# A change to a kernel

A Trainium2 kernel in raw Bass. Each change is traced through the code before it is run; then its result is given, and at the end why.

## The inputs

From the reference program:

~~~python
kernel_name = 'mk_gnn_ffn_d1_gnn_r8_933d51'
~~~

The reference program's inputs, by name, type and shape:

~~~text
x: float32 [1250, 512]
src: int32 [20000]
dst: int32 [20000]
L0_gnn_W_self: float32 [512, 512]
L0_gnn_W_neigh: float32 [512, 512]
L0_gnn_b: float32 [512]
L0_ffn_w_gate: float32 [1408, 512]
L0_ffn_w_up: float32 [1408, 512]
L0_ffn_w_down: float32 [512, 1408]
~~~

## The kernel

This version passes the check below. Parts that the changes do not touch are left out, as marked.

~~~python
from contextlib import ExitStack
import concourse.bass as bass
from concourse import mybir
F32 = mybir.dt.float32
F32R = mybir.dt.float32r
BF16 = mybir.dt.bfloat16
U16 = mybir.dt.uint16
I32 = mybir.dt.int32
ALU = mybir.AluOpType
ACT = mybir.ActivationFunctionType
P = 128
WIN = 50
ROUND = 12582912.0
LN_EPS = 1e-5
NORM_EPS = 1e-12
Q_EPS = 1e-5
SLOPE = 0.01
def gnn_ffn(nc, x, src, dst, w_self, w_neigh, bias, w_gate, w_up, w_down, out):
    N, D = x.shape
    E = src.shape[0]
    F = w_gate.shape[0]
    TP = 125
    NT = N // TP
    KD = D // P
    NF = F // P
    NC = -(-E // P)
    NCP = 160
    EPD = E // N
    SC = 5
    NB = 1 + NC // SC
    LASTB = N - WIN
    WINS = [(0, 14), (4, 22), (11, 31), (18, 40), (24, 50)]
    WINS_0 = [(0, 14), (4, 30)]
    WINS_N = [(8, 31), (17, 38), (26, 45), (35, 50), (45, 50)]
    HOTW = NT * max(b - a for a, b in WINS)
    assert (N, D, E, F) == (TP * NT, 512, EPD * N, 1408) and NC == 157 == 2 + SC * (NB - 1) and NT * WIN <= 512
    HOT = 7
    RW = 4 * P
    RAWS = 4
    DEG = [(0, 3), (3, 6), (6, NT)]
    DEG_SLOT = [36, 57]
    DEG_BLOCKS = [11, 20]
    CHECK, FLAG = 20, 27
    DEG_COL = 500
    TQ = 126
    CT = [(0, 3), (3, 6), (6, NT)]
    CW = 512
# ... lines 48 to 58 left out
    def place(name, shape, dt, region, offset=0):
        return nc.alloc_sbuf_tensor_at(name, shape, dt, offset=at[region] + offset)
    def small(name, shape, dt):
        width = {F32: 4, F32R: 4, I32: 4, BF16: 2, U16: 2}[dt]
        for n in shape[1:]:
            width *= n
        o = used["small"]
        used["small"] = o + -(-width // 32) * 32
        assert used["small"] <= 13184, 0
        return place(name, shape, dt, "small", o)
# ... lines 69 to 77 left out
    SB, SBS = 8, 3
    hot_src = place("hot_src", [P, SBS, SB, P], BF16, "tq_d")
    MAGS = 2
# ... lines 81 to 109 left out
    u_acc = place("u_acc", [P, 2, CW], F32, "y", 10 * CW * 4)
# ... lines 111 to 115 left out
    d_one = place("d_one", [P, 2, 2, CW], F32, "a", 38656)
# ... lines 117 to 130 left out
    flag = small("flag", [P, 1], I32)
    bias_b = small("bias_b", [P, D], F32)
    absum = small("absum", [P, 132], F32)
    nscale = small("nscale", [P, 132], F32)
# ... lines 135 to 152 left out
    with ExitStack() as ctx:
        bank = [ctx.enter_context(nc.psum_tensor(f"bank{i}", [P, 512], F32)) for i in range(8)]
        def bf(i):
            return bank[i][:, :].bitcast(BF16)
        def sem(name):
            return ctx.enter_context(nc.semaphore(name))
        const_done = sem("const_done")
        edges_in = sem("edges_in")
        LN_GROUPS = [(0, 1), (1, 2), (2, 4), (4, NT)]
        x_in = [sem(f"x_in{a}") for a, _ in LN_GROUPS]
        w_neigh_in = sem("w_neigh_in")
        w_self_in = sem("w_self_in")
        bias_in = sem("bias_in")
        raw_in = [sem(f"raw_in{i}") for i in range(RAWS)]
        out_done = sem("out_done")
        prep = sem("prep")
        edges_T = sem("edges_T")
        bn_done = sem("bn_done")
        stats = sem("stats")
        root = sem("root")
        rstd = sem("rstd")
        normed = sem("normed")
        xn_T = sem("xn_T")
        xnT_done = sem("xnT_done")
        y_ready = sem("y_ready")
        z_ready = sem("z_ready")
        yhi_done = sem("yhi_done")
        ylo_done = sem("ylo_done")
        z_out = sem("z_out")
        src_wide = sem("src_wide")
        hot_made = sem("hot_made")
        hot_used = sem("hot_used")
        zeroed = sem("zeroed")
        rows_set = sem("rows_set")
        checked = sem("checked")
        joined = sem("joined")
        block_done = sem("block_done")
        block_out = sem("block_out")
        abs_done = sem("abs_done")
        scales = sem("scales")
        nscales = sem("nscales")
        ternary = sem("ternary")
        SLOTS = 8 * NT
        FIRST = 6
        def chunks_in(slot):
            def upto(s):
                return 0 if s < FIRST else min(NC, -(-NC * (s - FIRST + 1) // (SLOTS - FIRST)))
            return range(upto(slot - 1), upto(slot))
        first_chunk = [0] + [2 + SC * (k - 1) for k in range(1, NB)]
        last_chunk = [c - 1 for c in first_chunk[1:]] + [NC - 1]
        def window(c):
            k = max(k for k in range(NB) if first_chunk[k] <= c)
            return k, *(WINS_0 if k == 0 else WINS_N if k == NB - 1 else WINS)[c - first_chunk[k]]
        def chunk_used(c):
            k = window(c)[0]
            return (block_done, k + 1) if c == last_chunk[k] else (hot_used, c + 1 - k)
        def blocks_ending(slot):
            return [k for k in range(NB) if last_chunk[k] in chunks_in(slot)]
# ... lines 211 to 222 left out
        JOBS = len(job_load)
        load_end = [sum(n for _, n in loads[:l + 1]) for l in range(len(loads))]
        assert JOBS == 3 * NF * KD
        def tq_of(j):
            if j < 2 * NF * KD:
                return tq_gu[:, j // KD, (j % KD) * P:(j % KD + 1) * P]
            o, f = down_order[j - 2 * NF * KD]
            return tq_d[:, o, f * P:(f + 1) * P]
        def raw_of(j):
            l, i = job_load[j]
            return raw[:, l % RAWS, i * P:(i + 1) * P]
        def mag_of(j):
            l, i = job_load[j]
            return (mag_early if l < LOADS1 else mag_late)[:, l % MAGS, i * P:(i + 1) * P]
        LOADS1 = 2 * NF + 3
        JOBS1 = load_end[LOADS1 - 1]
        def jobs_in(slot, lag):
            def upto(s):
                return max(0, min(JOBS1, -(-JOBS1 * (s - lag + 1) // (SLOTS - 16))))
            return range(upto(slot - 1), upto(slot))
        GB, GC = 50, 32
        GK, GQ = N // GB, NCP // GC
# ... lines 245 to 265 left out
        def x1_bank(t):
            return bank[t % 2 if t < 7 else 7]
        xhi_done = sem("xhi_done")
        xlo_done = sem("xlo_done")
        NL = len(loads) - LOADS1
        def down_jobs(n):
            lo, hi = (LOADS1 + max(0, min(NL, 3 * i // 2)) for i in (n, n + 1))
            return range(load_end[lo - 1], load_end[hi - 1])
        UNITS = [(0, 0), (0, 1), (1, 0), (1, 1), (0, 2), (1, 2)]
        UNITS += [(f, c) for f in range(2, NF - 3) for c in range(3)] + [(f, c) for c in (2, 0, 1) for f in range(NF - 3, NF)]
        NU = len(UNITS)
        assert NU == 3 * NF and CT[2][1] * TQ <= CW + CT[2][0] * TQ
        unit = {fc: u for u, fc in enumerate(UNITS)}
        first_of = [min(unit[f, c] for c in range(3)) for f in range(NF)]
        last_of = [max(unit[f, c] for c in range(3)) for f in range(NF)]
        LAG = 3
        TURN = ["G0", "U0", "D1", "G1", "U1", "D2", "G2", "U2", "D3", "G3", "U3", "D0"]
        def by_act(u, what):
            if what == "O":
                return u in (6, 8, 0, 1)
            return what in ("G0", "U0") or what in ("D1", "D3")[:2 if u < NU - 1 else 0]
        def width(u):
            a, b = CT[UNITS[u][1]]
            return (b - a) * TQ
        def before(u):
            f, c = UNITS[u]
            return unit.get((f - 1, c))
        turn_of = {}
        pieces = []
        FINAL = [unit[NF - 1, c] for c in (2, 0, 1)]
        for n in range(NU + LAG):
            for what in TURN:
                u = n - LAG if what[0] == "D" else n
                if 0 <= u < NU:
                    pieces.append((u, what))
                    turn_of[u, what] = n
            for u in FINAL:
                if n == {FINAL[0]: FINAL[0] + LAG + 1, FINAL[1]: NU + LAG - 2, FINAL[2]: NU + LAG - 1}[u]:
                    for t in range(*CT[UNITS[u][1]]):
                        pieces.append((t, "O"))
                        turn_of[t, "O"] = n
        index = {p: i for i, p in enumerate(pieces)}
        RING = [2, 6, 1, 0, 4, 3, 5]
        added = {}
        for p in pieces:
            if by_act(*p) and (p[1] == "O" or p[1][0] == "D" and UNITS[p[0]][0]):
                added[p] = len(added) + 1
        out_of = {t: v for v in FINAL for t in range(*CT[UNITS[v][1]])}
        stage = {}
        slot_before = {}
        for p in added:
            o = {"D1": 0, "D3": 1}[p[1]] if p[1] != "O" else len([q for q in stage if q[1] == "O"]) % 2
            same = [q for q in stage if stage[q][0] == o]
            stage[p] = (o, len(same) % 2)
            if len(same) >= 2:
                slot_before[p] = same[-2]
        took = {}
        for i, p in enumerate(pieces):
            took[p] = 1 + sum(by_act(*q) == by_act(*p) for q in pieces[:i])
        BANK7 = {(0, "U3"): ("X", 7), (1, "U1"): ("T", 1, 0), (1, "U3"): ("X", 8), (2, "U1"): ("T", 0, 1), (2, "U3"): ("X", 9),
                 (3, "U3"): ("T", 1, 1), (4, "U3"): ("T", 2, 0), (6, "U3"): ("T", 3, 0), (7, "U3"): ("T", 2, 1),
                 (8, "U3"): ("T", 3, 1)}
        for f in range(3, NF - 3):
            BANK7[first_of[f], "U3"] = ("T", f + 1, 0)
            if f < NF - 4:
                BANK7[last_of[f], "U3"] = ("T", f + 1, 1)
        for v, what in ((NU - 11, ("T", NF - 1, 0)), (NU - 10, ("T", NF - 2, 0)), (NU - 9, ("T", NF - 3, 1)),
                        (NU - 8, ("T", NF - 1, 1)), (NU - 7, ("T", NF - 2, 1))):
            BANK7[v, "U3"] = what
        t_slot = [f % 2 for f in range(NF - 1)] + [2]
        through7 = [("T", 0, 0)] + [BANK7[e] for e in sorted(BANK7)]
        turn_T = {e: i for i, e in enumerate(e for e in through7 if e[0] == "T")}
        piece_ready = sem("piece_ready")
        act_took = sem("act_took")
        dve_took = sem("dve_took")
        silu_done = sem("silu_done")
        h_done = sem("h_done")
        hhi_done = sem("hhi_done")
        hlo_done = sem("hlo_done")
        d_added = sem("d_added")
        t_ready = sem("t_ready")
        t_done = sem("t_done")
        def sg_of(u):
            return (sg[:, u % 2, :] if u < NU - 1 else bank[7])[:, 0:width(u)]
        def hh_of(u):
            return (hh[:, u % 2, :] if u < NU - 1 else bank[7])[:, 0:width(u)]
        def took_sem(u, what):
            return act_took if by_act(u, what) else dve_took
        def bank_of(u, what):
            return bank[RING[index[u, what] % len(RING)]]
        def nodes_of(u):
            a, b = CT[UNITS[u][1]]
            return slice(a * TQ, b * TQ)
        def job_of(u, what):
            f, k = UNITS[u][0], int(what[1])
            return {"G": KD * f + k, "U": KD * (NF + f) + k, "D": 2 * KD * NF + down_order.index((k, f))}[what[0]]
        def general_dve(dve, any_outside):
# ... lines 363 to 401 left out
        def degree_row(c):
            a, b = DEG[c]
            n = (b - a) * TP + (b - a) % 2
            for s in range(NT):
                last = nc.tensor.matmul(bank[7][0:2, 0:n], ones_r[0:TP, :], a_t[:, s, a * TP:a * TP + n],
                                        start=s == 0, stop=s == NT - 1)
            return last
        def degree_columns(c):
            a, b = DEG[c]
            for t in range(a, b):
                last = nc.tensor.matmul(bank[7][0:TP, DEG_COL + t:DEG_COL + t + 1], deg_row[0:1, (t - a) * TP:(t - a + 1) * TP],
                                        ones[0:1, 0:1], start=True, stop=True, skip_group_check=True)
            return last
# ... lines 415 to 437 left out
        def _(sp):
            def load_x(g):
                a, b = LN_GROUPS[g]
                rows = x[a * TP:b * TP, :].rearrange("(t p) d -> p t d", p=TP)
                sp.dma_start(x_sb[0:112, a:b, :], rows[0:112]).then_inc(x_in[g], 16)
                sp.dma_start(x_sb[112:TP, a:b, :], rows[112:TP]).then_inc(x_in[g], 16)
# ... lines 444 to 455 left out
            load_x(3)
            sp.dma_start(bias_b[:, :], bias.rearrange("(a n) -> a n", a=1).to_broadcast([P, D])).then_inc(bias_in, 16)
            for l, (w, n) in enumerate(loads):
                if l >= RAWS:
                    sp.wait_ge(ternary, load_end[l - RAWS])
                sp.dma_start(raw[:, l % RAWS, 0:n * P], w).then_inc(raw_in[l % RAWS], 16)
            for t, what in pieces:
                if what == "O":
                    if by_act(t, what):
                        sp.wait_ge(d_added, added[t, what])
                    else:
                        sp.wait_ge(dve_took, took[t, what])
                    sp.dma_start(out[t * TP:t * TP + 112, :], x_sb[0:112, t, :]).then_inc(out_done, 16)
                    if out_of[t] != NU - 1:
                        sp.dma_start(out[t * TP + 112:(t + 1) * TP, :], x_sb[112:TP, t, :]).then_inc(out_done, 16)
            sp.wait_ge(out_done, 32 * NT)
        @block.gpsimd
        def _(pool):
            nc.gpsimd.memset(e_i[:], -1).then_inc(const_done, 1)
            nc.gpsimd.memset(ident[:], 1.0).then_inc(const_done, 1)
            nc.gpsimd.memset(ident_b[:], 1.0).then_inc(const_done, 1)
            pool.wait_ge(const_done, 3)
            for m in (ident, ident_b):
                nc.gpsimd.affine_select(out=m[:], in_=m[:], compare_op=ALU.is_equal, fill=0.0, base=0,
                                        pattern=[[-1, P]], channel_multiplier=1).then_inc(const_done, 1)
            nc.gpsimd.memset(win0[:], 0.0).then_inc(const_done, 1)
            nc.gpsimd.iota(iota[:], pattern=[[1, 512]], base=0, channel_multiplier=0,
                           allow_small_or_imprecise_dtypes=True).then_inc(const_done, 1)
            nc.gpsimd.iota(blk0[:], pattern=[[GB, GK]], base=0, channel_multiplier=0,
                           allow_small_or_imprecise_dtypes=True).then_inc(const_done, 1)
            nc.gpsimd.memset(ones[:], 1.0).then_inc(const_done, 1)
            nc.gpsimd.memset(eps[:], LN_EPS).then_inc(const_done, 1)
            nc.gpsimd.memset(xn[:], 0.0).then_inc(const_done, 1)
            for j, (lo, hi) in enumerate(WINS):
                nc.gpsimd.iota(iota_w[j][:], pattern=[[WIN, NT], [1, hi - lo]], base=lo, channel_multiplier=0,
                               allow_small_or_imprecise_dtypes=True).then_inc(rows_set, 1)
            nc.gpsimd.memset(a_t[:, :, LASTB:N].bitcast(F32), 0.0).then_inc(zeroed, 1)
            nc.gpsimd.memset(base_f[:, 0:1], 0.0).then_inc(zeroed, 1)
            nc.gpsimd.memset(base_f[:, NB - 1:NB], float(LASTB)).then_inc(zeroed, 1)
            for k, wins in ((0, WINS_0), (NB - 1, WINS_N)):
                for j, (lo, hi) in enumerate(wins):
                    c = first_chunk[k] + j
                    nc.gpsimd.memset(win_lo[:, c:c + 1], float(lo)).then_inc(rows_set, 1)
                    nc.gpsimd.memset(win_hi[:, c:c + 1], float(hi - 1)).then_inc(rows_set, 1)
            for j, (lo, hi) in enumerate(WINS):
                cs = slice(first_chunk[1] + j, first_chunk[NB - 1], SC)
                nc.gpsimd.memset(win_lo[:, cs], float(lo)).then_inc(rows_set, 1)
                nc.gpsimd.memset(win_hi[:, cs], float(hi - 1)).then_inc(rows_set, 1)
            nc.gpsimd.memset(gap_w[:], WIN - 1.0).then_inc(rows_set, 1)
            nc.gpsimd.memset(least[:], 0.0).then_inc(rows_set, 1)
            pool.wait_ge(rows_set, SC + 2 * (len(WINS_0) + len(WINS_N) + SC) + 2)
            nc.gpsimd.memset(gap_w[:, 0:1], WINS_0[-1][1] - 1.0).then_inc(rows_set, 1)
            for c, k in enumerate(DEG_BLOCKS):
                nc.gpsimd.memset(least[:, k - 1:k], DEG[c][1] * TP + 1.0).then_inc(rows_set, 1)
            def scales_of(l):
                js = slice(load_end[l] - loads[l][1], load_end[l])
                pool.wait_ge(abs_done, load_end[l])
                nc.gpsimd.tensor_scalar(thr[:, js], absum[:, js], 0.5 / P, 0.5 * Q_EPS, ALU.mult, ALU.add).then_inc(scales, 1)
            for l in range(LOADS1):
                scales_of(l)
            for l in range(LOADS1, len(loads)):
                scales_of(l)
            nc.gpsimd.tensor_scalar(nscale[:], absum[:], 1.0 / P, Q_EPS, ALU.mult, ALU.add).then_inc(nscales, 1)
            def add_down(u, what):
                p = (u, what)
                o, slot = stage[p]
                pool.wait_ge(act_took, took[p])
                if (before(u), what) in added:
                    pool.wait_ge(d_added, added[before(u), what])
                to = acc[:, int(what[1]), nodes_of(u)]
                nc.gpsimd.tensor_tensor(to, to, d_one[:, o, slot, 0:width(u)], ALU.add).then_inc(d_added, 1)
            for n in range(NU + LAG):
                if 1 <= n < NU:
                    u = n - 1
                    w = width(u)
                    pool.wait_ge(silu_done, u + 1)
                    pool.wait_ge(dve_took, took[u, "U3"])
                    if u >= 2:
                        pool.wait_ge(hlo_done, u - 1)
                    nc.gpsimd.tensor_tensor(hh[:, u % 2, 0:w], sg[:, u % 2, 0:w], u_acc[:, u % 2, 0:w], ALU.mult).then_inc(h_done, 1)
                if (n - LAG, "D1") in added:
                    add_down(n - LAG, "D1")
                if 1 <= n < NU:
                    u = n - 1
                    w = width(u)
                    pool.wait_ge(hhi_done, u + 1)
                    if u >= h_slots:
                        pool.wait_ge(piece_ready, index[u - h_slots, "D0"] + 1)
                    nc.gpsimd.tensor_tensor(h_lo[:, u % h_slots, 0:w], hh[:, u % 2, 0:w], h_hi[:, u % h_slots, 0:w].bitcast(F32),
                                            ALU.subtract).then_inc(hlo_done, 1)
                if (n - LAG, "D3") in added:
                    add_down(n - LAG, "D3")
                for p in added:
                    if p[1] == "O" and turn_of[p] == n:
                        o, slot = stage[p]
                        pool.wait_ge(act_took, took[p])
                        nc.gpsimd.tensor_tensor(x_sb[:, p[0], :], x_sb[:, p[0], :], d_one[0:TP, o, slot, 0:D],
                                                ALU.add).then_inc(d_added, 1)
        @block.scalar
        def _(act):
            def layernorm_root(g, ready, var, sdev, done):
                a, b = g
                act.wait_ge(ready, b)
                nc.scalar.activation(sdev[0:TP, a:b], var[0:TP, a:b, 1], ACT.Sqrt, bias=eps[0:TP, :]).then_inc(done, 1)
            def spread_src(b):
                if b >= SBS:
                    act.wait_ge(*chunk_used(SB * (b - SBS + 1) - 1))
                n = min(SB, NC - SB * b)
                nc.scalar.activation(hot_src[:, b % SBS, 0:n, 0:TP],
                                     src_lo[:, SB * b:SB * b + n, None].to_broadcast([P, n, TP]), ACT.Copy).then_inc(src_wide, 1)
            def batches_in(slot):
                cs = chunks_in(slot + 3)
                return [c // SB for c in cs if c % SB == 0]
            def abs_of(j):
                l, i = job_load[j]
                act.wait_ge(raw_in[l % RAWS], 16 * (l // RAWS + 1))
                if i == 0 and l >= MAGS:
                    act.wait_ge(ternary, load_end[l - MAGS])
                if j == JOBS1:
                    act.wait_ge(rdeg_done, 1)
                nc.scalar.activation(mag_of(j), raw_of(j), ACT.Abs, accum_out=absum[:, j:j + 1]).then_inc(abs_done, 1)
            def degree_out(c):
                n = (DEG[c][1] - DEG[c][0]) * TP
                act.wait_ge(deg_rows, c + 1)
                nc.scalar.activation(deg_row[:, 0:n], bank[7][0:2, 0:n], ACT.Copy).then_inc(deg_row_out, 1)
            act.wait_ge(const_done, 11)
            for slot in range(SLOTS + 8):
# ... lines 583 to 585 left out
                if slot == FIRST + 1:
                    act.wait_ge(prep, 9)
                    _, bases = nc.values_load_multi_w_load_instructions(
                        base_i[0:1, :], engines=[act.engine], min_val=0, max_val=LASTB,
                        skip_runtime_bounds_check_because="base_f is clamped to 0..LASTB on the chip")
                for b in batches_in(slot):
                    spread_src(b)
                if slot == 0:
                    nc.scalar.activation(nrm[:, 0:1], eps[:], ACT.Sqrt)
                    layernorm_root(LN_GROUPS[0], stats, mv, sd, root)
                    act.wait_ge(xn_T, 1)
                    nc.scalar.activation(xnT[:, 0, 0:KD * TP], bank[3][:, 0:KD * TP], ACT.Copy).then_inc(xnT_done, 1)
                    layernorm_root(LN_GROUPS[1], stats, mv, sd, root)
                if slot == 6:
                    layernorm_root(LN_GROUPS[2], stats, mv, sd, root)
                if slot == 11:
                    layernorm_root(LN_GROUPS[3], stats, mv, sd, root)
                if i == 6 and t < NT:
                    act.wait_ge(y_ready, t + 1)
                    nc.scalar.activation(y_hi[:, t, :], bank[4 + t % 2][0:TP, :], ACT.Copy).then_inc(yhi_done, 1)
                if i == 5 and t + 1 < NT:
                    act.wait_ge(xn_T, t + 2)
                    nc.scalar.activation(xnT[:, t + 1, 0:KD * TP], bank[3][:, 0:KD * TP], ACT.Copy).then_inc(xnT_done, 1)
                if slot < SLOTS:
                    for j in jobs_in(slot, 6):
                        abs_of(j)
                    for k in blocks_ending(slot):
                        if k == NB - 1:
                            continue
                        act.wait_ge(block_done, k + 1)
                        if k == 0:
                            act.wait_ge(zeroed, 3)
                            to, cols = a_t[:, :, 0:WINS_0[-1][1]], slice(0, WINS_0[-1][1])
                        else:
                            act.wait_ge(block_out, k)
                            to, cols = a_t[:, :, 1:N][:, :, bass.ds(bases[k], WIN - 1)], slice(1, WIN)
                        nc.scalar.activation(to, bank[k % 3][0:TP, 0:NT * WIN].rearrange("p (s d) -> p s d", d=WIN)[:, :, cols],
                                             ACT.Copy).then_inc(block_out, 1)
                    if slot - 1 in DEG_SLOT:
                        degree_out(DEG_SLOT.index(slot - 1))
            def root_of(t):
                act.wait_ge(stats1, t + 1)
                nc.scalar.activation(sd1[0:TP, t:t + 1], mv1[0:TP, t:t + 1, 1], ACT.Sqrt, bias=eps[0:TP, :]).then_inc(root1, 1)
            def normalize1(t):
                act.wait_ge(rstd1, 2 * t + 2)
                if t >= 2:
                    act.wait_ge(x1n_T, t - 1)
                nc.scalar.activation(xn[0:TP, t % 2, :], x_sb[:, t, :], ACT.Identity, bias=shift[0:TP, t:t + 1],
                                     scale=rs1[0:TP, t:t + 1]).then_inc(normed1, 1)
            def x1_high(t):
                act.wait_ge(x1n_T, t + 1)
                if t == 8:
                    act.wait_ge(ternary, JOBS)
                nc.scalar.activation(x1_hi[:, t, :, :].rearrange("p k s -> p (k s)"), x1_bank(t)[:, 0:KD * TQ],
                                     ACT.Copy).then_inc(xhi_done, 1)
            def ternary_out(f, down):
                act.wait_ge(t_ready, turn_T["T", f, down] + 1)
                if 2 <= f < NF - 1:
                    act.wait_ge(piece_ready, index[last_of[f - 2], "D0" if down else "U3"] + 1)
                if not down:
                    nc.scalar.activation(t_gu[:, t_slot[f], :, :].rearrange("p a d -> p (a d)"), bf(7)[:, 0:2 * D],
                                         ACT.Sign).then_inc(t_done, 1)
                else:
                    nc.scalar.activation(t_d[:, t_slot[f], :], bf(7)[:, 0:D], ACT.Sign).then_inc(t_done, 1)
            for n in range(NT):
# ... lines 651 to 671 left out
                for j in down_jobs(n):
                    abs_of(j)
            def take(u, what, to):
                if took[u, what] == 1:
                    act.wait_ge(nscales, 1)
                act.wait_ge(piece_ready, index[u, what] + 1)
                j = job_of(u, what)
                nc.scalar.activation(to, bank_of(u, what)[:, 0:width(u)], ACT.Copy, scale=nscale[:, j:j + 1]).then_inc(act_took, 1)
            for n in range(NU + LAG):
                if n < NU:
                    w = width(n)
                    if n >= 2:
                        act.wait_ge(silu_done, n - 1)
                    take(n, "G0", g_acc[:, n % 2, 0:w])
                    if n >= 2:
                        act.wait_ge(h_done, n - 1)
                    take(n, "U0", u_acc[:, n % 2, 0:w])
                if n == 0:
                    normalize1(NT - 2)
# ... lines 691 to 693 left out
                if n == 2:
                    normalize1(NT - 1)
                if 1 <= n <= NU:
                    u = n - 1
                    wu = width(u)
                    act.wait_ge(dve_took, took[u, "G3"])
                    nc.scalar.activation(sg_of(u), g_acc[:, u % 2, 0:wu], ACT.Silu).then_inc(silu_done, 1)
                for what in ("D1", "D2", "D3"):
                    v = n - LAG
                    if 0 <= v and by_act(v, what):
                        o = int(what[1])
                        if (v, what) not in added:
                            take(v, what, acc[:, o, nodes_of(v)])
                        else:
                            if (v, what) in slot_before:
                                act.wait_ge(d_added, added[slot_before[v, what]])
                            take(v, what, d_one[:, stage[v, what][0], stage[v, what][1], 0:width(v)])
                    if what == "D2" and n - 1 > 4 and (n - 1, "U3") in BANK7:
                        ternary_out(*BANK7[n - 1, "U3"][1:])
                    if what == "D2" and 1 <= n <= NU:
                        act.wait_ge(h_done, u + 1)
                        if u >= h_slots:
                            act.wait_ge(piece_ready, index[u - h_slots, "D0"] + 1)
                        nc.scalar.activation(h_hi[:, u % h_slots, 0:wu], hh_of(u), ACT.Copy).then_inc(hhi_done, 1)
                if n == 1:
                    ternary_out(1, 0)
                    x1_high(8)
                elif n == 2:
                    ternary_out(0, 1)
                    x1_high(9)
                elif n in (3, 4) and (n, "U3") in BANK7:
                    ternary_out(*BANK7[n, "U3"][1:])
                for p in added:
                    if p[1] == "O" and turn_of[p] == n:
                        o, slot = stage[p]
                        if p in slot_before:
                            act.wait_ge(d_added, added[slot_before[p]])
                        act.wait_ge(piece_ready, index[p] + 1)
                        nc.scalar.activation(d_one[0:TP, o, slot, 0:D], bank_of(*p)[0:TP, :], ACT.Copy).then_inc(act_took, 1)
            for t in range(*CT[UNITS[NU - 1][1]]):
                act.wait_ge(dve_took, took[t, "O"])
                nc.scalar.dma_start(out[t * TP + 112:(t + 1) * TP, :], x_sb[112:TP, t, :]).then_inc(out_done, 16)
        @block.vector
        def _(dve):
            steps = [0]
            def link(ins):
                steps[0] += 1
                ins.then_inc(prep, 1)
                dve.wait_ge(prep, steps[0])
            def normalize(t):
                if t >= 2:
                    dve.wait_ge(xn_T, t - 1)
                nc.vector.tensor_scalar(xn[0:TP, t % 2, :], x_sb[:, t, :], mv[0:TP, t, 0:1], rs[0:TP, t:t + 1],
                                        ALU.subtract, ALU.mult).then_inc(normed, 1)
            def statistics(g):
                dve.wait_ge(x_in[LN_GROUPS.index(g)], 32)
                for t in range(*g):
                    nc.vector.bn_stats(bn[0:TP, t, :], x_sb[:, t, :]).then_inc(bn_done, 1)
                for t in range(*g):
                    dve.wait_ge(bn_done, t + 1)
                    nc.vector.bn_aggr(mv[0:TP, t, :], bn[0:TP, t, :]).then_inc(stats, 1)
            def reciprocals(i):
                a, b = LN_GROUPS[i]
                dve.wait_ge(root, i + 1)
                nc.vector.reciprocal(rs[0:TP, a:b], sd[0:TP, a:b]).then_inc(rstd, 1)
                dve.wait_ge(rstd, i + 1)
            def ternary_of(j):
                dve.wait_ge(scales, job_load[j][0] + 1)
                nc.vector.scalar_tensor_tensor(out=tq_of(j), in0=mag_of(j), scalar=thr[:, j:j + 1], in1=raw_of(j),
                                               op0=ALU.is_gt, op1=ALU.mult).then_inc(ternary, 1)
# ... lines 764 to 776 left out
            link(nc.vector.tensor_scalar(src_hi[:], tmp[:], ROUND, ROUND, ALU.add, ALU.subtract))
            link(nc.vector.scalar_tensor_tensor(out=src_lo[:], in0=src_hi[:], scalar=-float(TP), in1=srcs, op0=ALU.mult, op1=ALU.add))
            dve.wait_ge(zeroed, 3)
            link(nc.vector.tensor_scalar(base_f[:, 1:NB - 1], firsts[:, first_chunk[1]:first_chunk[NB - 1]:SC], float(LASTB), 0.0,
# ... lines 781 to 788 left out
            link(nc.vector.scalar_tensor_tensor(out=key[:, 0:NC], in0=src_hi[:, 0:NC], scalar=float(WIN), in1=rel[:, 0:NC],
                                                op0=ALU.mult, op1=ALU.add))
            link(nc.vector.tensor_copy(dst_f[:], dsts))
            assert steps[0] == 11
# ... lines 793 to 795 left out
            def check_windows():
                dve.wait_ge(rows_set, SC + 2 * (len(WINS_0) + len(WINS_N) + SC) + 5)
                cs = slice(0, first_chunk[NB - 2])
                link(nc.vector.tensor_tensor(win_lo[:, 0:NC], rel[:, 0:NC], win_lo[:, 0:NC], ALU.subtract))
# ... lines 800 to 809 left out
                link(nc.vector.scalar_tensor_tensor(out=win_lo[:, 0:NC], in0=win_lo[:, 0:NC], scalar=0.0, in1=win_hi[:, 0:NC],
                                                    op0=ALU.is_ge, op1=ALU.mult, accum_out=inside[:, 0:1]))
                link(nc.vector.tensor_tensor(gap[:], base_f[:, 0:NB - 1], gap_w[:], ALU.add))
                link(nc.vector.tensor_tensor(gap[:], gap[:], base_f[:, 1:NB], ALU.subtract))
                link(nc.vector.tensor_tensor(least[:], base_f[:, 1:NB], least[:], ALU.subtract))
# ... lines 815 to 817 left out
            def join(k):
                dve.wait_ge(block_out, min(k + 1, NB - 1))
                if k == NB - 1:
                    dve.wait_ge(block_done, NB)
                cols = slice(0, 1) if k < NB - 1 else slice(WINS_N[0][0], WIN)
                to = a_t[:, :, bass.ds(bases[k], 1)] if k < NB - 1 else a_t[:, :, LASTB + WINS_N[0][0]:N]
                nc.vector.tensor_tensor(to, bank[k % 3][0:TP, 0:NT * WIN].rearrange("p (s d) -> p s d", d=WIN)[:, :, cols],
                                        to.bitcast(F32), ALU.add).then_inc(joined, 1)
            for slot in range(SLOTS + 8):
                t, i = divmod(slot, 8)
                if slot == 5:
                    statistics(LN_GROUPS[2])
                if slot == 7:
                    reciprocals(2)
                if slot == 10:
                    statistics(LN_GROUPS[3])
                if slot == 12:
                    reciprocals(3)
                if i == 0 and 1 <= t and t + 1 < NT:
                    normalize(t + 1)
                if i == 1 and 1 <= t <= NT:
                    dve.wait_ge(z_ready, t)
                    if t == 1:
                        dve.wait_ge(bias_in, 16)
                    nc.vector.tensor_tensor(z[:, t - 1, :], bank[6][0:TP, :], bias_b[0:TP, :], ALU.add).then_inc(z_out, 1)
                if i == 2 and 1 <= t <= NT:
                    dve.wait_ge(yhi_done, t)
                    if t - 1 == NT - MAGS:
                        dve.wait_ge(ternary, JOBS1)
                    nc.vector.tensor_tensor(y_lo[:, t - 1, :], bank[4 + (t - 1) % 2][0:TP, :],
                                            y_hi[:, t - 1, :].bitcast(F32), ALU.subtract).then_inc(ylo_done, 1)
                if slot < SLOTS:
                    for c in chunks_in(slot + 1):
                        if c % SB == 0:
                            b, n = c // SB, min(SB, NC - c)
                            dve.wait_ge(src_wide, b + 1)
                            nc.vector.tensor_tensor(hot_src[:, b % SBS, 0:n, 0:TP], iota[:, None, 0:TP].to_broadcast([P, n, TP]),
                                                    hot_src[:, b % SBS, 0:n, 0:TP], ALU.is_equal)
                        if c >= HOT:
                            dve.wait_ge(*chunk_used(c - HOT))
                        k, lo, hi = window(c)
                        numbers, to = iota_w[c - first_chunk[k]][:] if 0 < k < NB - 1 else None, hot_dst[:, c % HOT, 0:NT * (hi - lo)]
                        if numbers is None:
                            numbers = iota[:, 0:NT * WIN].rearrange("p (s d) -> p s d", d=WIN)[:, :, lo:hi]
                            to = to.rearrange("p (s d) -> p s d", d=hi - lo)
                        nc.vector.tensor_scalar(to, numbers, key[:, c:c + 1], None, ALU.is_equal).then_inc(hot_made, 1)
                if slot == FIRST + 2:
                    dve.wait_ge(prep, 9)
                    _, bases = nc.values_load_multi_w_load_instructions(
                        base_i[0:1, :], engines=[dve.engine], min_val=0, max_val=LASTB,
                        skip_runtime_bounds_check_because="base_f is clamped to 0..LASTB on the chip")
                for k in blocks_ending(slot - 2):
                    if k:
# ... lines 871 to 875 left out
                    nc.vector.tensor_scalar(flag[:], bank[7][:, 0:1], float(E + P * (NB - 1)), None, ALU.is_lt).then_inc(checked, 1)
                    dve.wait_ge(checked, 2)
                    any_outside = dve.value_load(flag[0:1, 0:1])
                for j in jobs_in(slot, 10):
                    ternary_of(j)
            general_dve(dve, any_outside)
            def inverse_degrees(a, b, columns, step):
                dve.wait_ge(deg_ready, columns)
                nc.vector.tensor_scalar(rs[0:TP, a:b], bank[7][0:TP, DEG_COL + a:DEG_COL + b], 1.0, None, ALU.max).then_inc(rdeg_done, 1)
                dve.wait_ge(rdeg_done, step + 1)
                nc.vector.reciprocal(rdeg[0:TP, a:b], rs[0:TP, a:b]).then_inc(rdeg_done, 1)
                dve.wait_ge(rdeg_done, step + 2)
            inverse_degrees(0, DEG[1][1], 2, 0)
            def neighbour_sum(t):
                dve.wait_ge(n_ready, t + 1)
                dve.wait_ge(z_out, t + 1)
                nc.vector.scalar_tensor_tensor(out=z[:, t, :], in0=bank[4 + t % 2][0:TP, :], scalar=rdeg[0:TP, t:t + 1],
                                               in1=z[:, t, :], op0=ALU.mult, op1=ALU.add).then_inc(hsum, 1)
            def leak(t):
                dve.wait_ge(hsum, t + 1)
                nc.vector.scalar_tensor_tensor(out=z[:, t, :], in0=z[:, t, :], scalar=SLOPE, in1=z[:, t, :],
                                               op0=ALU.mult, op1=ALU.max).then_inc(leaky, 1)
            def residual(t, between=None):
                dve.wait_ge(norms, t + 1)
                nc.vector.tensor_scalar(nrm[0:TP, t:t + 1], nrm[0:TP, t:t + 1], NORM_EPS, None, ALU.max).then_inc(inv_done, 1)
                dve.wait_ge(inv_done, 2 * t + 1)
                nc.vector.reciprocal(inv[0:TP, t:t + 1], nrm[0:TP, t:t + 1]).then_inc(inv_done, 1)
                if between is not None:
                    leak(between)
                dve.wait_ge(inv_done, 2 * t + 2)
                nc.vector.scalar_tensor_tensor(out=x_sb[:, t, :], in0=z[:, t, :], scalar=inv[0:TP, t:t + 1],
                                               in1=x_sb[:, t, :], op0=ALU.mult, op1=ALU.add).then_inc(x1_done, 1)
                dve.wait_ge(x1_done, t + 1)
                nc.vector.bn_stats(bn[0:TP, t, :], x_sb[:, t, :]).then_inc(bn_done, 1)
                dve.wait_ge(bn_done, NT + t + 1)
                nc.vector.bn_aggr(mv1[0:TP, t, :], bn[0:TP, t, :]).then_inc(stats1, 1)
            def shift1(t):
                dve.wait_ge(root1, t + 1)
                nc.vector.reciprocal(rs1[0:TP, t:t + 1], sd1[0:TP, t:t + 1]).then_inc(rstd1, 1)
                dve.wait_ge(rstd1, 2 * t + 1)
                nc.vector.scalar_tensor_tensor(out=shift[0:TP, t:t + 1], in0=mv1[0:TP, t, 0:1], scalar=-1.0, in1=rs1[0:TP, t:t + 1],
                                               op0=ALU.mult, op1=ALU.mult).then_inc(rstd1, 1)
            def x1_low(t):
                dve.wait_ge(xhi_done, t + 1)
                nc.vector.tensor_tensor(x1_lo[:, t, 0:KD * TQ], x1_bank(t)[:, 0:KD * TQ],
                                        x1_hi[:, t, :, :].rearrange("p k s -> p (k s)").bitcast(F32),
                                        ALU.subtract).then_inc(xlo_done, 1)
# ... lines 923 to 931 left out
                    x1_low(n - 4)
                for j in down_jobs(n - 1):
                    ternary_of(j)
                if n == 2:
                    inverse_degrees(DEG[2][0], DEG[2][1], 3, 2)
            shift1(NT - 2)
            x1_low(6)
            def take(u, what):
                w, k, j = width(u), int(what[1]), job_of(u, what)
                to = {"G": g_acc[:, u % 2, 0:w], "U": u_acc[:, u % 2, 0:w], "D": acc[:, k, nodes_of(u)]}[what[0]]
                if took[u, what] == 1:
                    dve.wait_ge(nscales, 1)
                dve.wait_ge(piece_ready, index[u, what] + 1)
                if what in ("G1", "U1"):
                    dve.wait_ge(act_took, took[u, what[0] + "0"])
                elif what[0] != "D":
                    dve.wait_ge(dve_took, took[u, what[0] + str(k - 1)])
                elif (before(u), what) in added:
                    dve.wait_ge(d_added, added[before(u), what])
                elif UNITS[u][0]:
                    dve.wait_ge(dve_took, took[before(u), what])
                if what[0] == "D" and UNITS[u][0] == 0:
                    nc.vector.tensor_scalar(to, bank_of(u, what)[:, 0:w], nscale[:, j:j + 1], None, ALU.mult).then_inc(dve_took, 1)
                else:
                    nc.vector.scalar_tensor_tensor(out=to, in0=bank_of(u, what)[:, 0:w], scalar=nscale[:, j:j + 1], in1=to,
                                                   op0=ALU.mult, op1=ALU.add).then_inc(dve_took, 1)
            def low_of_h(u):
                w = width(u)
                dve.wait_ge(hhi_done, u + 1)
                dve.wait_ge(hlo_done, u)
                nc.vector.tensor_tensor(h_lo[:, u % h_slots, 0:w], hh_of(u), h_hi[:, u % h_slots, 0:w].bitcast(F32),
                                        ALU.subtract).then_inc(hlo_done, 1)
            for n in range(NU + LAG):
                for what in TURN:
                    u = n - LAG if what[0] == "D" else n
                    if 0 <= u < NU and not by_act(u, what):
                        take(u, what)
                    if n == 3 and what == "U1":
                        x1_low(9)
                    if n == NU - 1 and what == "U3":
                        dve.wait_ge(silu_done, NU)
                        dve.wait_ge(dve_took, took[n, "U3"])
                        dve.wait_ge(h_done, NU - 1)
                        nc.vector.tensor_tensor(hh_of(n), sg_of(n), u_acc[:, n % 2, 0:width(n)], ALU.mult).then_inc(h_done, 1)
                    if n == NU and what == "D2":
                        low_of_h(NU - 1)
                if n == 0:
                    residual(NT - 1)
# ... lines 980 to 983 left out
                for t, what in pieces:
                    if what == "O" and n == turn_of[t, what] and not by_act(t, what):
                        dve.wait_ge(piece_ready, index[t, what] + 1)
                        nc.vector.tensor_tensor(x_sb[:, t, :], bank_of(t, what)[0:TP, :], x_sb[:, t, :],
                                                ALU.add).then_inc(dve_took, 1)
        @block.tensor
        def _(pe):
            def transpose_xn(t, ready, to, done, n=TP):
                pe.wait_ge(ready, t + 1)
                for k in range(KD):
                    last = nc.tensor.transpose(to[:, k * n:(k + 1) * n], xn[0:n, t % 2, k * P:(k + 1) * P], ident[0:n, 0:n])
                last.then_inc(done, 1)
            def add_chunk(c):
                pe.wait_ge(hot_made, c + 1)
                k, lo, hi = window(c)
                if c == first_chunk[k] and k >= 3:
                    if k == 3:
                        pe.wait_ge(block_out, 1)
                    else:
                        pe.wait_ge(joined, k - 3)
                nc.tensor.matmul(bank[k % 3][0:TP, 0:NT * WIN].rearrange("p (s d) -> p s d", d=WIN)[:, :, lo:hi],
                                 hot_src[:, c // SB % SBS, c % SB, 0:TP],
# ... lines 1006 to 1010 left out
            for slot in range(SLOTS):
# ... lines 1012 to 1020 left out
                if i == 4 and t >= 1:
                    pe.wait_ge(z_out, t)
                if slot == 4:
                    pe.wait_ge(w_self_in, 16)
# ... lines 1025 to 1044 left out
                if k == KD - 1:
                    last.then_inc(z_ready if half else y_ready, 1)
                if i == 4 and t + 1 < NT:
                    transpose_xn(t + 1, normed, bank[3], xn_T)
                for c in chunks_in(slot):
                    add_chunk(c)
                if slot in DEG_SLOT:
                    c = DEG_SLOT.index(slot)
                    pe.wait_ge(block_out, DEG_BLOCKS[c])
                    pe.wait_ge(joined, DEG_BLOCKS[c] - 1)
                    degree_row(c).then_inc(deg_rows, 1)
                if slot - 3 in DEG_SLOT:
# ... lines 1057 to 1059 left out
            def ternary_in(f, down):
                pe.wait_ge(ternary, JOBS if down else JOBS1)
                if not down:
                    for a in range(2):
                        for k in range(KD):
                            last = nc.tensor.transpose(bf(7)[:, a * D + k * P:a * D + (k + 1) * P],
                                                       tq_gu[:, a * NF + f, k * P:(k + 1) * P], ident_b[:])
                else:
                    for o in range(KD):
                        last = nc.tensor.transpose(bf(7)[:, o * P:(o + 1) * P], tq_d[:, o, f * P:(f + 1) * P], ident_b[:])
                last.then_inc(t_ready, 1)
            general_pe(pe, any_outside)
            for n in range(NT):
                if n == 0:
                    pe.wait_ge(joined, NB - 1)
                if n >= 2:
                    pe.wait_ge(hsum, n - 1)
# ... lines 1077 to 1097 left out
            def through_bank7(e):
                i = through7.index(e)
                if through7[i - 1][0] == "T":
                    pe.wait_ge(t_done, turn_T[through7[i - 1]] + 1)
                else:
                    pe.wait_ge(xlo_done, through7[i - 1][1] + 1)
                if e[0] == "T":
                    ternary_in(e[1], e[2])
                else:
                    transpose_xn(e[1], normed1, bank[7], x1n_T, TQ)
            for i, (u, what) in enumerate(pieces):
                if i >= len(RING):
                    old = pieces[i - len(RING)]
                    pe.wait_ge(took_sem(*old), took[old])
                else:
                    pe.wait_ge(*{2: (joined, NB - 1), 6: (z_out, NT), 0: (xlo_done, 7), 1: (xlo_done, 6), 4: (hsum, NT - 1),
                                 3: (squares, NT), 5: (hsum, NT)}[RING[i]])
                if what == "O":
                    v = out_of[u]
                    pe.wait_ge(dve_took, took[v, "D0"])
                    for o in range(1, KD):
                        if by_act(v, f"D{o}"):
                            pe.wait_ge(d_added, added[v, f"D{o}"])
                    for k in range(KD):
                        last = nc.tensor.transpose(bank_of(u, what)[0:TP, k * P:(k + 1) * P], acc[:, k, u * TQ:u * TQ + TP], ident[:])
# ... lines 1123 to 1149 left out
_INS = ["x", "src", "dst", "L0_gnn_W_self", "L0_gnn_W_neigh", "L0_gnn_b", "L0_ffn_w_gate", "L0_ffn_w_up", "L0_ffn_w_down"]
def kernel(**inputs):
# ... lines 1152 to 1156 left out
    for name in _INS:
        a = np.ascontiguousarray(inputs[name])
        arrays[f"in_{name}"] = a
        args.append(nc.dram_tensor(f"in_{name}", a.shape, mybir.dt.from_np(a.dtype), kind="ExternalInput").ap())
    shape = arrays["in_x"].shape
    args.append(nc.dram_tensor("out_x", shape, F32, kind="ExternalOutput").ap())
# ... lines 1163 to 1166 left out
~~~

## The check

Each version is built for the chip and then run in the instruction-level simulator with its race detector on. The run must end, and the outputs must be finite and agree with the reference within bounds. A version can fail by a data race, a semaphore race, a deadlock, NaN or inf, wrong values, a read of memory that it has not written, or a refusal by the build. The simulator fills memory that was never written with NaN and refuses most reads of bytes that still belong to an earlier tile.

## Change 1, to the kernel above

~~~diff
--- before.py
+++ after.py
@@ -179,6 +179,7 @@
         yhi_done = sem("yhi_done")
         ylo_done = sem("ylo_done")
         z_out = sem("z_out")
+        z_done = sem("z_done")
         src_wide = sem("src_wide")
         hot_made = sem("hot_made")
         hot_used = sem("hot_used")
@@ -279,11 +280,12 @@
         first_of = [min(unit[f, c] for c in range(3)) for f in range(NF)]
         last_of = [max(unit[f, c] for c in range(3)) for f in range(NF)]
         LAG = 3
+        EARLY = 5
         TURN = ["G0", "U0", "D1", "G1", "U1", "D2", "G2", "U2", "D3", "G3", "U3", "D0"]
         def by_act(u, what):
             if what == "O":
                 return u in (6, 8, 0, 1)
-            return what in ("G0", "U0") or what in ("D1", "D3")[:2 if u < NU - 1 else 0]
+            return what in ("G0", "U0") or what == "U1" and u < EARLY or what in ("D1", "D3")[:2 if u < NU - 1 else 0]
         def width(u):
             a, b = CT[UNITS[u][1]]
             return (b - a) * TQ
@@ -308,13 +310,13 @@
         RING = [2, 6, 1, 0, 4, 3, 5]
         added = {}
         for p in pieces:
-            if by_act(*p) and (p[1] == "O" or p[1][0] == "D" and UNITS[p[0]][0]):
+            if by_act(*p) and (p[1] in ("O", "U1") or p[1][0] == "D" and UNITS[p[0]][0]):
                 added[p] = len(added) + 1
         out_of = {t: v for v in FINAL for t in range(*CT[UNITS[v][1]])}
         stage = {}
         slot_before = {}
         for p in added:
-            o = {"D1": 0, "D3": 1}[p[1]] if p[1] != "O" else len([q for q in stage if q[1] == "O"]) % 2
+            o = {"D1": 0, "D3": 1, "U1": 0}[p[1]] if p[1] != "O" else len([q for q in stage if q[1] == "O"]) % 2
             same = [q for q in stage if stage[q][0] == o]
             stage[p] = (o, len(same) % 2)
             if len(same) >= 2:
@@ -513,6 +515,11 @@
                 nc.gpsimd.tensor_scalar(thr[:, js], absum[:, js], 0.5 / P, 0.5 * Q_EPS, ALU.mult, ALU.add).then_inc(scales, 1)
             for l in range(LOADS1):
                 scales_of(l)
+            pool.wait_ge(bias_in, 16)
+            pool.wait_ge(joined, NB - 1)
+            for t in range(NT):
+                pool.wait_ge(z_out, t + 1)
+                nc.gpsimd.tensor_tensor(z[:, t, :], z[:, t, :], bias_b[0:TP, :], ALU.add).then_inc(z_done, 1)
             for l in range(LOADS1, len(loads)):
                 scales_of(l)
             nc.gpsimd.tensor_scalar(nscale[:], absum[:], 1.0 / P, Q_EPS, ALU.mult, ALU.add).then_inc(nscales, 1)
@@ -535,6 +542,11 @@
                     nc.gpsimd.tensor_tensor(hh[:, u % 2, 0:w], sg[:, u % 2, 0:w], u_acc[:, u % 2, 0:w], ALU.mult).then_inc(h_done, 1)
                 if (n - LAG, "D1") in added:
                     add_down(n - LAG, "D1")
+                if (n, "U1") in added:
+                    o, slot = stage[n, "U1"]
+                    pool.wait_ge(act_took, took[n, "U1"])
+                    to = u_acc[:, n % 2, 0:width(n)]
+                    nc.gpsimd.tensor_tensor(to, to, d_one[:, o, slot, 0:width(n)], ALU.add).then_inc(d_added, 1)
                 if 1 <= n < NU:
                     u = n - 1
                     w = width(u)
@@ -603,6 +615,9 @@
                 if i == 6 and t < NT:
                     act.wait_ge(y_ready, t + 1)
                     nc.scalar.activation(y_hi[:, t, :], bank[4 + t % 2][0:TP, :], ACT.Copy).then_inc(yhi_done, 1)
+                if i == 2 and 1 <= t <= NT:
+                    act.wait_ge(z_ready, t)
+                    nc.scalar.activation(z[:, t - 1, :], bank[6][0:TP, :], ACT.Copy).then_inc(z_out, 1)
                 if i == 5 and t + 1 < NT:
                     act.wait_ge(xn_T, t + 2)
                     nc.scalar.activation(xnT[:, t + 1, 0:KD * TP], bank[3][:, 0:KD * TP], ACT.Copy).then_inc(xnT_done, 1)
@@ -708,6 +723,11 @@
                             if (v, what) in slot_before:
                                 act.wait_ge(d_added, added[slot_before[v, what]])
                             take(v, what, d_one[:, stage[v, what][0], stage[v, what][1], 0:width(v)])
+                    if what == "D1" and n < NU and by_act(n, "U1"):
+                        o, slot = stage[n, "U1"]
+                        if (n, "U1") in slot_before:
+                            act.wait_ge(d_added, added[slot_before[n, "U1"]])
+                        take(n, "U1", d_one[:, o, slot, 0:width(n)])
                     if what == "D2" and n - 1 > 4 and (n - 1, "U3") in BANK7:
                         ternary_out(*BANK7[n - 1, "U3"][1:])
                     if what == "D2" and 1 <= n <= NU:
@@ -835,11 +855,6 @@
                     reciprocals(3)
                 if i == 0 and 1 <= t and t + 1 < NT:
                     normalize(t + 1)
-                if i == 1 and 1 <= t <= NT:
-                    dve.wait_ge(z_ready, t)
-                    if t == 1:
-                        dve.wait_ge(bias_in, 16)
-                    nc.vector.tensor_tensor(z[:, t - 1, :], bank[6][0:TP, :], bias_b[0:TP, :], ALU.add).then_inc(z_out, 1)
                 if i == 2 and 1 <= t <= NT:
                     dve.wait_ge(yhi_done, t)
                     if t - 1 == NT - MAGS:
@@ -888,7 +903,7 @@
             inverse_degrees(0, DEG[1][1], 2, 0)
             def neighbour_sum(t):
                 dve.wait_ge(n_ready, t + 1)
-                dve.wait_ge(z_out, t + 1)
+                dve.wait_ge(z_done, t + 1)
                 nc.vector.scalar_tensor_tensor(out=z[:, t, :], in0=bank[4 + t % 2][0:TP, :], scalar=rdeg[0:TP, t:t + 1],
                                                in1=z[:, t, :], op0=ALU.mult, op1=ALU.add).then_inc(hsum, 1)
             def leak(t):
@@ -944,6 +959,8 @@
                 dve.wait_ge(piece_ready, index[u, what] + 1)
                 if what in ("G1", "U1"):
                     dve.wait_ge(act_took, took[u, what[0] + "0"])
+                elif what == "U2" and (u, "U1") in added:
+                    dve.wait_ge(d_added, added[u, "U1"])
                 elif what[0] != "D":
                     dve.wait_ge(dve_took, took[u, what[0] + str(k - 1)])
                 elif (before(u), what) in added:
~~~

### Trace

1. The diff, in order.
 - New semaphore `z_done`.
 - `EARLY = 5`; `by_act` gives "U1" with u<5 to the scalar engine.
 - `added` and `stage` take "U1" with o=0, so `d_one[:, 0, slot]` and `d_added` numbers change.
 - Pool, after `scales_of` for LOADS1 loads: waits `bias_in`, `joined`, `z_out`; adds `bias_b` into `z`; increments `z_done`.
 - Pool FFN loop: U1 add into `u_acc`.
 - Scalar slot loop: copies bank 6 to `z[:, t-1]`, increments `z_out`.
 - Scalar FFN loop: takes U1 into `d_one`.
 - Vector: bank 6 + bias add removed; `neighbour_sum` waits `z_done`; U2 waits `d_added`.

2. Numbering of `d_added`. `UNITS` begins (0,0),(0,1),(1,0), so D1/D3 of u=0,1 (f=0) are not in `added`, and the first staged D is u=2 at n=5. `added` therefore gives U1 of u=0..4 the numbers 1..5, then (2,D1)=6 and (2,D3)=7. Does Pool increment in that order? Per n it runs `add_down(D1)`, U1, the `h_lo` subtract, `add_down(D3)`, then O. `TURN` has D1 before U1 before D3, with O last. n=0..4 gives 1..5 and n=5 gives 6, 7. Numbers and order agree, and only Pool increments `d_added`.

3. Numbering of `act_took`. `took` counts pieces by engine in `TURN` order: for the scalar engine G0, U0, D1, U1, D3. The scalar loop issues G0, U0, then in the "D1" pass D1 followed by U1, then D3. n=0: G0=1, U0=2, U1=3. n=3: G0, U0, (0,D1), (3,U1), (0,D3). n=5: no U1. Same order; the vector counts merely lose five entries, and the vector loop skips U1 through `not by_act`. `x1_low(9)` at `n == 3 and what == "U1"` is a separate `if`, so it still runs.

4. Staging slots for o=0. U1(0) slot 0, U1(1) slot 1, U1(2) slot 0 after `slot_before` U1(0) with d_added>=1, U1(3) slot 1 after 2, U1(4) slot 0 after 3, (2,D1) slot 1 after U1(3) with d_added>=4. The existing D1 code reads `slot_before` from the same dictionary, so the shift of parity reaches it. Writes wait for the Pool read of the slot's previous tenant.

5. Data chain on `u_acc`. The scalar engine writes U0 into `u_acc[n%2]`, then `d_one`; Pool waits `took[n, "U1"]`, a cumulative count that includes U0, and adds. Vector U2 waits `added[u, "U1"]`; U3 waits dve_took of U2; for u=5 on, U1 stays on Vector and U2 waits dve_took. Reuse at n=2: U0(2) waits h_done>=1, which is Pool's multiply of u=0. The product waits took of U3. Each access is ordered. Operands are fp32 SBUF on Pool, so Pool's lack of a PSUM port is respected.

6. Earlier use of `d_one`. It lies at "a"+38656, 8192 bytes, ending at 46848; `a_t` would hold 10*1250*4 = 50000 bytes per partition if it begins region "a" (its placement is not printed), so `d_one` may overlay it. Before, the first write was at n=5; now it is at n=0. Could PE still be reading `a_t`? The scalar write waits `piece_ready` for (0,U1), index 3. The pieces loop follows the `for n in range(NT)` neighbour loop on PE. The Trainium skill's TensorE page says MATMULs start and complete in program order, so the neighbour reads have ended. Anything that lives together with `a_t` must lie elsewhere, which leaves little that could still occupy these bytes at n=0..4.

7. Ring and stall check at n=0. PE pieces: G0..U3 are indices 0..7; index 3 is bank `RING[3]`=0, guarded by xlo_done>=7. Piece 10 reuses bank 0 and waits act_took>=3 through `took_sem`. PE reaches index 9 without U1 having been taken. Scalar U1(0)'s own wait is piece_ready 4. Vector U2(0) waits d_added 1; Pool at n=0 does U1 with no earlier FFN wait. G3(0) then follows, and silu(0) at scalar n=1 needs it, after U1(0) in scalar order. No cycle in the printed lines.

8. One hidden spot bears on step 7: lines 691-693 on the scalar engine, between `normalize1(NT - 2)` at n=0 and `normalize1(NT - 1)` at n=2. If they held at n=0 a wait for Vector's `residual(NT - 1)`, which comes after U2(0), U1(0) would sit behind it and a cycle would form. The lines are left out and are not guessed at.

9. Later trips. n=1: Pool waits silu_done 1 and U3(0), multiplies, then waits act_took of U1(1); the scalar engine issues silu(0), then U1(1), then `h_hi` after h_done 1. Pool's h_lo waits hhi_done 1, after its U1 add. Vector U2(1) waits d_added 2. n=4 has the same shape: U1(4) needs d_added 3. The tail is n=NU+LAG-1: `n < NU` guards the new scalar code, and (n,"U1") is absent from `added` for n>=5.

10. The z path. PE refills bank 6 after `pe.wait_ge(z_out, t)` at i=4; the scalar engine copies z[t-1] at slot 8t+2. t=1 is slot 10; t=10 is slot 82, inside `range(SLOTS + 8)` = 88. Does the scalar engine need PE work beyond slot 8t+4 to reach slot 8t+2? Its block_done waits concern blocks ending in earlier slots; `spread_src` waits chunks about eight slots behind its look-ahead of three; `abs_of` waits `ternary`, made by Vector around a slot or two later, which in turn needs chunks used about three slots back. PE has finished through 8t+3, so the chain ends. The copy is placed before that slot's `abs_of`.

11. Pool's waits. joined must reach NB-1=31; `join` runs for k=1..31, the last near slot 81, and needs nothing from loads past LOADS1, since the slot loop stops at JOBS1. bias_in is 16 from one DMA issued by SP ahead of the weight loads. z_out reaches 10 from the scalar slot loop. The later `scales_of` serve Vector's `down_jobs`, after the slot loop. Vector `neighbour_sum(t)` waits z_done t+1. The PE ring wait (z_out, NT) now certifies the last scalar read of bank 6, the access that matters. bias_b's only printed reader has moved with its wait.

12. Could writing `z` from another engine break an overlay that Vector order used to protect? The placement of `z` is left out; the removed code had no separate wait for such an overlay (unlike `y_lo`, with its ternary wait). Nothing printed shows one.

13. Weighing: the counts, slots and handoffs agree on every printed line. The riskiest new access is the scalar write of U1(0) into `d_one` over `a_t`, closed by the wait `act.wait_ge(piece_ready, index[u, what] + 1)` with PE's in-order matmuls. Remaining risk is in the hidden lines 691-693 and the placement of `z`. The forecast is a pass.

Verdict before the run: it passes the check (chance of passing: 80 in 100).

### Result

The version passed the check. It also gave the right result on a Trainium2 chip.

## Why change 1 passed

A near version failed with a data race:

~~~text
RaceCondition: Single-core race (core 0)
READ(acc_90) without proper synchronization with prior op WRITE(acc_90) which is DVE instruction #770, but this READ is only synchronized with DVE instructions through #768.
[cut]
~~~

From that version to this one:

~~~diff
--- before.py
+++ after.py
@@ -960,6 +960,6 @@
                 if what in ("G1", "U1"):
                     dve.wait_ge(act_took, took[u, what[0] + "0"])
-                elif (u, what[0] + str(k - 1)) in added:
-                    dve.wait_ge(d_added, added[u, what[0] + str(k - 1)])
+                elif what == "U2" and (u, "U1") in added:
+                    dve.wait_ge(d_added, added[u, "U1"])
                 elif what[0] != "D":
                     dve.wait_ge(dve_took, took[u, what[0] + str(k - 1)])
~~~

The easiest place to break was the branch in Vector's `take`. The new hand-off needs `elif what == "U2" and (u, "U1") in added:` with a `d_added` wait, because for units below `EARLY` Pool now makes the U1 add to `u_acc` that U2 builds on. The near version tested `(u, what[0] + str(k - 1)) in added`. "D1" entries are also in `added`, so D2 took that branch and waited only for Pool's D1 add, which touches another slice of `acc`. It skipped `dve.wait_ge(dve_took, took[before(u), what])`, the wait for Vector's previous D2 write to the same `acc[:, 2, nodes_of(u)]`.

The message fits: a read of `acc_90` after DVE write #770, synchronised only through #768. The reader is not named; it is likely D2 of unit NU-2 = 31 after D2 of unit 30. Up to turn NU-1, U3's wait on U2 covers the D2 issued earlier in the same turn; in the tail no U3 remains. Unit 32 has no D1 in `added`, so it escapes.

The rule comes from the Trainium skill's VectorE page: the DRAIN does not make a same-engine read-after-write safe, and a semaphore is one of the cures it names. The race detector reported the missing wait. Naming "U2" sends D2 back to its own wait. The near version on a chip: not run.

The trace in hindsight. Steps 2 to 5 carried the forecast: 1 to 5 for U1 in `added`, then 6 and 7, with matching slots and the U2 wait. However, step 5 checked only U2 and U3 after the new branch. It did not ask whether D2 still reaches `took[before(u), what]`, the spot where the near version raced, and step 13 ranked `d_one` over `a_t` as riskiest instead. Steps 6, 8 and 12 rested on left-out placement of `a_t`, left-out scalar lines and the placement of `z`. The passing result settles them for the simulator: no cycle and no reported race. The right chip result is separate evidence for its run only.

To carry over. When a wait chain such as `take` gains a branch for a piece handed to another engine, run every kind of piece (G, U and D) through the chain and confirm each still reaches the wait for the last writer of its own accumulator slice, the tail turns included.
